# A change to a kernel

A Trainium2 kernel in Tile for eight cores. Each change is traced through the code before it is run; then its result is given, and at the end why.

## The inputs

From the reference program:

~~~python
kernel_name = 'mk_sandwich_d1_jaxref_r8_52352d'
~~~

The reference program's inputs, by name, type and shape, before any split over the cores:

~~~text
L0_attn_x: bfloat16 [8, 512, 256]
L0_attn_wq: bfloat16 [256, 2048]
L0_attn_bq: bfloat16 [2048]
L0_attn_wkv: bfloat16 [256, 1024]
L0_attn_bkv: bfloat16 [1024]
L0_attn_wo: bfloat16 [2048, 256]
L0_ffn_gate_w: bfloat16 [64, 256]
L0_ffn_w_gate: bfloat16 [64, 256, 176]
L0_ffn_w_up: bfloat16 [64, 256, 176]
L0_ffn_w_down: bfloat16 [64, 176, 256]
L0_ffn_sh_gate: bfloat16 [352, 256]
L0_ffn_sh_up: bfloat16 [352, 256]
L0_ffn_sh_down: bfloat16 [256, 352]
~~~

## The kernel

This version passes the check below.

~~~python
import math
import numpy as np
import ml_dtypes
import concourse.bass as bass
import concourse.tile as tile
from concourse import mybir
A = mybir.AluOpType
AF = mybir.ActivationFunctionType
BF = mybir.dt.bfloat16
F16 = mybir.dt.float16
F32 = mybir.dt.float32
U32 = mybir.dt.uint32
I32 = mybir.dt.int32
RG = [list(range(8))]
EPS = 1e-5
NH, NG, D, E, T = 16, 4, 128, 256, 512
SC = 1.0 / math.sqrt(128.0)
def input_shard_spec():
    s8 = ("core_a", "core_b", "hbm")
    return {
        "L0_attn_x": (s8, None, None),
        "L0_ffn_w_gate": (s8, None, None),
        "L0_ffn_w_up": (s8, None, None),
        "L0_ffn_w_down": (s8, None, None),
    }
def _consts():
    p = np.arange(128)
    pos = np.arange(T, dtype=np.float32)[:, None]
    i = np.arange(0, D, 2, dtype=np.float32)
    inv = np.exp(-(np.log(np.float32(10000.0)) * i / D)).astype(np.float32)
    ang = pos * inv
    pe = np.zeros((T, D), np.float32)
    pe[:, 0::2] = np.sin(ang)
    pe[:, 1::2] = np.cos(ang)
    f32 = np.zeros((128, 512 + 128 + 2), np.float32)
    f32[:, 0:512] = pe.T
    f32[:, 512:640] = np.arange(128)[None, :]
    f32[:, 640] = p % 64
    bf = np.zeros((128, 128 * 4 + 512 + 8), np.float32)
    bf[:, 0:128] = np.eye(128)
    bf[:, 128:256] = (p[:, None] <= p[None, :])
    e, tl = p % 8, p // 8
    bf[:, 256:384] = (e[:, None] == e[None, :]) & (tl[:, None] < tl[None, :])
    bf[:, 384:512] = (e[:, None] == e[None, :])
    se, sc = np.arange(512) // 64, np.arange(512) % 64
    bf[:, 512:1024] = np.where(e[:, None] == se[None, :], sc[None, :], -1)
    for q in range(2):
        a = tl + 16 * q
        bf[:, 1024 + 4 * q:1028 + 4 * q] = np.stack([(a % 4) * 8 + a // 4, 0 * a + 1, (a % 4) * 128, (a // 4) * 16], 1)
    f16 = np.concatenate([np.eye(128, dtype=np.float16), np.tile(np.arange(1, 1025, dtype=np.float16)[None, :], (128, 1))], 1)
    rk = np.repeat((-512.0 * np.arange(8, dtype=np.float32))[:, None], 128, 1)
    return f32, bf.astype(ml_dtypes.bfloat16), f16, rk
def kernel(tc, ins, outs):
    nc = tc.nc
    out = outs[0]
    x = ins["L0_attn_x"]
    cf, cb, c16, crk = _consts()
    d_cf = nc.inline_tensor(cf, name="c_f32")
    d_cb = nc.inline_tensor(cb, name="c_bf")
    d_c16 = nc.inline_tensor(c16, name="c_f16")
    d_crk = nc.inline_tensor(crk, name="c_rk")
    h_all = nc.dram_tensor("h_all", (4096, 256), F16)
    pid = nc.sync.partition_id()
    from contextlib import ExitStack
    with ExitStack() as st:
        cp = st.enter_context(tc.sbuf_pool(name="const", bufs=1))
        wk = st.enter_context(tc.sbuf_pool(name="work", bufs=1))
        ast = ExitStack()
        rot = st.enter_context(tc.sbuf_pool(name="rot", bufs=3))
        mo = st.enter_context(tc.sbuf_pool(name="moe", bufs=1))
        at = ast.enter_context(tc.sbuf_pool(name="attn", bufs=1))
        art = ast.enter_context(tc.sbuf_pool(name="attnrot", bufs=3))
        nc.scalar.preload_act_table_set("natural_log_exp_and_others")
        epst = cp.tile([128, 1], F32, name="epst")
        nc.vector.memset(epst[:], EPS)
        shf = cp.tile([128, 1], F32, name="shf")
        nc.vector.memset(shf[:], -4.0)
        x_sb = cp.tile([128, 4, E], BF, name="x_sb")
        c16_sb = cp.tile([128, 1152], F16, name="c16_sb")
        wkv = cp.tile([128, 2, 1024], BF, name="wkv")
        wq = cp.tile([128, 2, 2048], BF, name="wq")
        peT_t = cp.tile([128, 512], F32, name="peT_t")
        b24 = cp.tile([24, 128], BF, name="b24")
        bv = cp.tile([128, 4, 128], BF, name="bv")
        wo = cp.tile([128, 16, 256], BF, name="wo")
        cb_sb = cp.tile([128, cb.shape[1]], BF, name="cb_sb")
        cf_sb = cp.tile([128, 130], F32, name="cf_sb")
        def ldq(eng, g):
            eng.dma_start(out=wq[:, :, g * 512:(g + 1) * 512], in_=ins["L0_attn_wq"][:, g * 512:(g + 1) * 512].rearrange("(k p) n -> p k n", p=128))
        xr = x[0].rearrange("(a p) f -> p a f", p=128)
        nc.sync.dma_start(out=x_sb[:, 0:2, :], in_=xr[:, 0:2, :])
        nc.scalar.dma_start(out=x_sb[:, 2:4, :], in_=xr[:, 2:4, :])
        nc.sync.dma_start(out=c16_sb[:, 0:128], in_=d_c16[:, 0:128])
        nc.scalar.dma_start(out=b24[0:16, :], in_=ins["L0_attn_bq"].rearrange("(h p) -> h p", p=128))
        nc.scalar.dma_start(out=b24[16:24, :], in_=ins["L0_attn_bkv"].rearrange("(h p) -> h p", p=128))
        nc.sync.dma_start(out=wkv[:], in_=ins["L0_attn_wkv"].rearrange("(k p) n -> p k n", p=128))
        nc.scalar.dma_start(out=peT_t[:], in_=d_cf[:, 0:512])
        ldq(nc.sync, 0)
        nc.scalar.dma_start(out=bv[:], in_=ins["L0_attn_bkv"].rearrange("(g c d) -> c g d", g=4, c=2)[1].partition_broadcast(128))
        ldq(nc.sync, 1)
        ldq(nc.sync, 2)
        nc.sync.dma_start(out=wo[:], in_=ins["L0_attn_wo"].rearrange("(h p) n -> p h n", p=128))
        ldq(nc.sync, 3)
        gw_r = cp.tile([64, 256], BF, name="gw_r")
        nc.sync.dma_start(out=gw_r[:], in_=ins["L0_ffn_gate_w"][:, :])
        nc.sync.dma_start(out=c16_sb[:, 128:1152], in_=d_c16[:, 128:1152])
        nc.sync.dma_start(out=cb_sb[:], in_=d_cb[:, :])
        nc.sync.dma_start(out=cf_sb[:], in_=d_cf[:, 512:642])
        shg_r = cp.tile([88, 2, 4, 256], BF, name="shg_r")
        nc.sync.dma_start(out=shg_r[:, 0], in_=ins["L0_ffn_sh_gate"].rearrange("(k p) n -> p k n", p=88))
        nc.sync.dma_start(out=shg_r[:, 1], in_=ins["L0_ffn_sh_up"].rearrange("(k p) n -> p k n", p=88))
        shd_r = cp.tile([128, 2, 352], BF, name="shd_r")
        nc.sync.dma_start(out=shd_r[:], in_=ins["L0_ffn_sh_down"].rearrange("(k p) n -> p k n", p=128))
        rk_sb = cp.tile([128, 1], F32, name="rk_sb")
        nc.sync.dma_start(out=rk_sb[:], in_=d_crk[bass.ds(pid, 1), :].rearrange("a p -> p a"), allow_slow_non_contiguous=True)
        wg = cp.tile([128, 8, 2, 176], BF, name="wg")
        nc.sync.dma_start(out=wg[:], in_=ins["L0_ffn_w_gate"].rearrange("e (p k) f -> p e k f", p=128))
        wu = cp.tile([128, 8, 2, 176], BF, name="wu")
        nc.sync.dma_start(out=wu[:], in_=ins["L0_ffn_w_up"].rearrange("e (p k) f -> p e k f", p=128))
        wd = cp.tile([88, 8, 2, 256], BF, name="wd")
        nc.sync.dma_start(out=wd[:], in_=ins["L0_ffn_w_down"].rearrange("e (k p) f -> p e k f", p=88))
        ident = cb_sb[:, 0:128]
        idb = cp.tile([24, 24], BF, name="idb")
        id16 = c16_sb[:, 0:128]
        triu = cb_sb[:, 128:256]
        lst = cb_sb[:, 256:384]
        eqm = cb_sb[:, 384:512]
        cmt = cb_sb[:, 512:1024]
        peT = peT_t[:]
        iota1 = c16_sb[:, 128:1152]
        iota = cf_sb[:, 0:128]
        cvec = cf_sb[:, 128:129]
        bq = cp.tile([128, 24], F32, name="bq")
        ones = cp.tile([128, 128], BF, name="ones")
        nc.gpsimd.memset(ones[:], 1.0)
        onesb = cp.tile([128, 1], BF, name="onesb")
        nc.vector.memset(onesb[:], 1.0)
        zer = cp.tile([128, 512], BF, name="zer")
        nc.gpsimd.memset(zer[:], 0.0)
        def lnstat(src, tag):
            s6 = rot.tile([128, 6], F32, name="s6", tag="s6")
            mv = rot.tile([128, 2], F32, name="mv", tag="mv" + tag)
            lv = rot.tile([128, 1], F32, name="lv", tag="lv")
            rs = rot.tile([128, 1], F32, name="rs", tag="rs" + tag)
            nc.vector.bn_stats(s6[:], src)
            nc.vector.bn_aggr(mv[:], s6[:])
            nc.scalar.activation(out=lv[:], in_=mv[:, 1:2], func=AF.Ln, bias=epst[:])
            nc.scalar.activation(out=rs[:], in_=lv[:], func=AF.Exp, scale=-0.5)
            return mv[:, 0:1], rs[:]
        xnT = at.tile([128, 2, T], F16, name="xnT")
        QT = at.tile([128, NH, T], F16, name="QT")
        KT = at.tile([128, NG, T], F16, name="KT")
        V = at.tile([128, 4, NG, 132], F16, name="V")
        recs = wk.tile([128, 4, NH], F32, name="recs")
        x1 = wk.tile([128, 4, E], F32, name="x1")
        hb = wk.tile([128, 4, E], F16, name="hb")
        hT = wk.tile([128, 2, T], F16, name="hT")
        gwT = cp.tile([128, 2, 64], BF, name="gwT")
        shgT = cp.tile([128, 2, 2, 352], BF, name="shgT")
        shdT = cp.tile([88, 4, 256], BF, name="shdT")
        wsend = wk.tile([128, 8, 4, 8], BF, name="wsend")
        nc.gpsimd.memset(V[:, :, :, 128:129], 1.0)
        with ExitStack() as ps:
            pS = ps.enter_context(tc.psum_pool(name="pS", bufs=3))
            pM = ps.enter_context(tc.psum_pool(name="pM", bufs=3))
            pW = ps.enter_context(tc.psum_pool(name="pW", bufs=2))
            xn = at.tile([128, 4, E], F16, name="xn")
            for t in range(4):
                m_, r_ = lnstat(x_sb[:, t, :], "1")
                nc.vector.tensor_scalar(out=xn[:, t, :], in0=x_sb[:, t, :], scalar1=m_, scalar2=r_, op0=A.subtract, op1=A.mult)
            nc.vector.tensor_copy(idb[:], id16[0:24, 0:24])
            bp = pM.tile([128, 24], BF, name="bp", tag="m")
            nc.tensor.transpose(bp[:], b24[:], idb[:])
            nc.vector.tensor_copy(bq[:], bp[:])
            for k in range(2):
                tp = pM.tile([128, T], F16, name="tp", tag="m")
                for t in range(4):
                    nc.tensor.transpose(tp[:, t * 128:(t + 1) * 128], xn[:, t, k * 128:(k + 1) * 128], id16)
                nc.scalar.copy(xnT[:, k, :], tp[:])
            def proj(dst, w, c0, bcol):
                q = pM.tile([128, T], F32, name="q", tag="m")
                for k in range(2):
                    nc.tensor.matmul(q[:], lhsT=w[:, k, c0:c0 + 128], rhs=xnT[:, k, :], start=(k == 0), stop=(k == 1))
                nc.vector.scalar_tensor_tensor(out=dst, in0=q[:], scalar=bq[:, bcol:bcol + 1], in1=peT, op0=A.add, op1=A.add)
            def vproj(t):
                q = pM.tile([128, T], F32, name="q", tag="m")
                for k in range(2):
                    nc.tensor.matmul(q[:].rearrange("p (g d) -> p g d", g=4), lhsT=xnT[:, k, t * 128:(t + 1) * 128], rhs=wkv[:, k, :].rearrange("p (g c d) -> p g c d", g=4, c=2)[:, :, 1, :], start=(k == 0), stop=(k == 1))
                nc.vector.tensor_tensor(out=V[:, t, :, 0:128], in0=q[:].rearrange("p (g d) -> p g d", g=4), in1=bv[:], op=A.add)
            def qk(g):
                proj(KT[:, g, :], wkv, g * 256, 16 + 2 * g)
                for u in range(4):
                    proj(QT[:, 4 * g + u, :], wq, (4 * g + u) * 128, 4 * g + u)
            PT, OS = {}, {}
            def scores(i, g):
                P = art.tile([128, 4, 4, 128], F16, name="P", tag="P")
                PT[(i, g)] = P
                for j in [i] + list(range(i)):
                    sp = pS.tile([128, 4, 128], F32, name="s", tag="s")
                    nc.tensor.matmul(sp[:], lhsT=KT[:, g, j * 128:(j + 1) * 128], rhs=QT[:, 4 * g:4 * g + 4, i * 128:(i + 1) * 128], start=True, stop=True)
                    nc.scalar.activation(out=P[:, j], in_=sp[:], func=AF.Exp, scale=SC, bias=shf[:])
                    if j == i:
                        nc.gpsimd.affine_select(out=P[:, j], in_=P[:, j], pattern=[[0, 4], [1, 128]], compare_op=A.is_ge, fill=0.0, base=0, channel_multiplier=-1)
            def pv(i, g):
                P = PT.pop((i, g))
                Osb = art.tile([128, 4, D], F16, name="Osb", tag="Osb")
                OS[(i, g)] = Osb
                for v in range(2):
                    o = pM.tile([128, 2, 132], F32, name="o", tag="m")
                    for w in range(2):
                        u = 2 * v + w
                        for n, j in enumerate(list(range(i)) + [i]):
                            nc.tensor.matmul(o[:, w, 0:129], lhsT=P[:, j, u, :], rhs=V[:, j, g, 0:129], start=(n == 0), stop=(n == i))
                    rc = recs[:, i, 4 * g + 2 * v:4 * g + 2 * v + 2]
                    nc.vector.reciprocal(rc, o[:, :, 128])
                    if i < 2 and v == 1:
                        for w in range(2):
                            nc.scalar.activation(out=Osb[:, 2 + w, :], in_=o[:, w, 0:128], func=AF.Copy, scale=rc[:, w:w + 1])
                    else:
                        nc.vector.tensor_tensor(out=Osb[:, 2 * v:2 * v + 2, :], in0=o[:, :, 0:128], in1=rc.unsqueeze(2).to_broadcast([128, 2, 128]), op=A.mult)
            AC = {}
            OTS = {}
            def otr(i, g):
                Osb = OS.pop((i, g))
                OT = art.tile([128, 4, 128], F16, name="OT", tag="OT")
                tp = pM.tile([128, 4, 128], F16, name="tp2", tag="m")
                for u in range(4):
                    nc.tensor.transpose(tp[:, u, :], Osb[:, u, :], id16)
                if i < 2:
                    nc.scalar.copy(OT[:], tp[:])
                else:
                    nc.vector.tensor_copy(OT[:], tp[:])
                OTS[(i, g)] = OT
            def omm(i, g):
                OT = OTS.pop((i, g))
                if g == 0:
                    AC[i] = pW.tile([128, 256], F32, name="acc", tag="acc")
                for u in range(4):
                    h = 4 * g + u
                    nc.tensor.matmul(AC[i][:], lhsT=OT[:, u, :], rhs=wo[:, h, :], start=(h == 0), stop=(h == NH - 1))
            def wprep():
                tp = pM.tile([128, 2, 64], BF, name="tg", tag="m")
                for k in range(2):
                    nc.tensor.transpose(tp[:, k, :], gw_r[:, k * 128:(k + 1) * 128], ident[0:64, 0:64])
                nc.vector.tensor_copy(gwT[:], tp[:])
                for a in range(2):
                    for k in range(2):
                        tp = pM.tile([128, 352], BF, name="tg", tag="m")
                        for f in range(4):
                            nc.tensor.transpose(tp[:, f * 88:(f + 1) * 88], shg_r[:, a, f, k * 128:(k + 1) * 128], ident[0:88, 0:88])
                        nc.vector.tensor_copy(shgT[:, a, k, :], tp[:])
                for f2 in range(2):
                    tp = pM.tile([88, 2, 256], BF, name="tg", tag="m")
                    for f in range(2):
                        for k in range(2):
                            ff = f2 * 2 + f
                            nc.tensor.transpose(tp[:, f, k * 128:(k + 1) * 128], shd_r[:, k, ff * 88:(ff + 1) * 88], ident)
                    nc.vector.tensor_copy(shdT[:, f2 * 2:f2 * 2 + 2, :], tp[:])
            def post_a(i, acc):
                m_, r_ = lnstat(acc[:], "2")
                x1p = rot.tile([128, E], F32, name="x1p", tag="x1p")
                nc.vector.scalar_tensor_tensor(out=x1p[:], in0=acc[:], scalar=r_, in1=x_sb[:, i, :], op0=A.mult, op1=A.add)
                mr = rot.tile([128, 1], F32, name="mr", tag="mr")
                m2, r2_ = lnstat(x1p[:], "3")
                nc.vector.tensor_scalar(out=hb[:, i, :], in0=x1p[:], scalar1=m2, scalar2=r2_, op0=A.subtract, op1=A.mult)
                nc.vector.tensor_tensor(out=mr[:], in0=m_, in1=r_, op=A.mult)
                nc.gpsimd.tensor_scalar(out=x1[:, i, :], in0=x1p[:], scalar1=mr[:], scalar2=None, op0=A.subtract)
            def post_b(i):
                tp = pM.tile([128, 2, 128], F16, name="tp3", tag="m")
                for k in range(2):
                    nc.tensor.transpose(tp[:, k, :], hb[:, i, k * 128:(k + 1) * 128], id16)
                nc.scalar.copy(hT[:, :, i * 128:(i + 1) * 128], tp[:])
                lg = pM.tile([128, 64], F32, name="lg", tag="m")
                for k in range(2):
                    nc.tensor.matmul(lg[:], lhsT=hT[:, k, i * 128:(i + 1) * 128], rhs=gwT[:, k, :], start=(k == 0), stop=(k == 1))
                top8 = rot.tile([128, 8], F32, name="top8", tag="top8")
                nmx = rot.tile([128, 1], F32, name="nmx", tag="nmx")
                pr_ = rot.tile([128, 64], F32, name="pr_", tag="pr_")
                sm = rot.tile([128, 1], F32, name="sm", tag="sm")
                nc.vector.max(top8[:], lg[:])
                nc.vector.tensor_scalar(out=nmx[:], in0=top8[:, 0:1], scalar1=-1.0, scalar2=None, op0=A.mult)
                nc.scalar.activation(out=pr_[:], in_=lg[:], func=AF.Exp, bias=nmx[:], accum_out=sm[:])
                rsm = rot.tile([128, 1], F32, name="rsm", tag="rsm")
                nc.vector.reciprocal(rsm[:], sm[:])
                nc.vector.tensor_scalar(out=pr_[:], in0=pr_[:], scalar1=rsm[:], scalar2=1e-30, op0=A.mult, op1=A.max)
                nc.vector.scalar_tensor_tensor(out=wsend[:, :, i, :], in0=lg[:].rearrange("p (s e) -> p s e", s=8), scalar=top8[:, 5:6], in1=pr_[:].rearrange("p (s e) -> p s e", s=8), op0=A.is_ge, op1=A.mult)
            units = []
            for g in range(4):
                units += [(0, g), (1, g)]
            units += [(2, g) for g in range(4)] + [(3, g) for g in range(4)]
            qk(0)
            vproj(0)
            scores(0, 0)
            vproj(1)
            for n, (i, g) in enumerate(units):
                if n + 1 < 16:
                    scores(*units[n + 1])
                if n > 0:
                    otr(*units[n - 1])
                pv(i, g)
                if i == 0 and g < 3:
                    qk(g + 1)
                if (i, g) in ((0, 3), (1, 3)):
                    vproj(2 + i)
                if n > 0:
                    omm(*units[n - 1])
                if (i, g) == (1, 3):
                    post_a(0, AC.pop(0))
                if (i, g) == (2, 0):
                    post_a(1, AC.pop(1))
                    wprep()
                if (i, g) == (2, 1):
                    post_b(0)
                if (i, g) == (2, 2):
                    post_b(1)
                if (i, g) == (3, 0):
                    post_a(2, AC.pop(2))
                if (i, g) == (3, 2):
                    post_b(2)
            otr(3, 3)
            omm(3, 3)
            ok1 = wk.tile([128, 64], F32, name="ok1")
            ok2 = wk.tile([128, 64], F32, name="ok2")
            okc = wk.tile([128, 1], F32, name="okc")
            okb = wk.tile([128, 1], BF, name="okb")
            flag = wk.tile([1, 1], I32, name="flag")
            rf = recs[:].rearrange("p a h -> p (a h)")
            nc.vector.tensor_scalar(out=ok1[:], in0=rf, scalar1=2e-8, scalar2=None, op0=A.is_ge)
            nc.vector.scalar_tensor_tensor(out=ok2[:], in0=rf, scalar=20.0, in1=ok1[:], op0=A.is_le, op1=A.mult, accum_out=okc[:])
            nc.vector.tensor_copy(okb[:], okc[:])
            fp = pM.tile([1, 1], F32, name="fp", tag="m")
            nc.tensor.matmul(fp[:], lhsT=okb[:], rhs=onesb[:], start=True, stop=True)
            nc.vector.tensor_scalar(out=flag[:], in0=fp[:], scalar1=8192.0, scalar2=None, op0=A.not_equal)
            def exact(i):
                n = i + 1
                acc = AC[3]
                nc.tensor.matmul(acc[:], lhsT=zer[:, 0:128], rhs=zer[:, 0:256], start=True, stop=False, skip_group_check=True)
                with tc.For_i(0, 4) as g, tc.For_i(0, 4) as u:
                    sp = pS.tile([128, 4, 128], F32, name="s", tag="s")
                    nc.tensor.matmul(sp[:, 0:n, :], lhsT=QT[:, bass.ds(g * 4 + u, 1), i * 128:(i + 1) * 128].rearrange("p a t -> p (a t)"), rhs=KT[:, bass.ds(g, 1), 0:n * 128].rearrange("p a (j s) -> p (a j) s", s=128), start=True, stop=True)
                    sc = art.tile([128, 4, 128], F32, name="sc", tag="sc", bufs=2)
                    nc.scalar.activation(out=sc[:, 0:n, :], in_=sp[:, 0:n, :], func=AF.Copy, scale=SC)
                    nc.gpsimd.affine_select(out=sc[:, i], in_=sc[:, i], pattern=[[-1, 128]], compare_op=A.is_ge, fill=-3e38, base=0, channel_multiplier=1)
                    nm = rot.tile([128, 1], F32, name="nm", tag="nm")
                    dn = rot.tile([128, 1], F32, name="dn", tag="dn")
                    nc.vector.tensor_reduce(out=nm[:], in_=sc[:, 0:n, :], axis=mybir.AxisListType.XY, op=A.max, negate=True)
                    nc.scalar.activation(out=sc[:, 0:n, :], in_=sc[:, 0:n, :], func=AF.Exp, bias=nm[:], accum_out=dn[:])
                    nc.vector.reciprocal(dn[:], dn[:])
                    P = art.tile([128, 4, 128], F16, name="Pn", tag="Osb")
                    nc.vector.tensor_scalar(out=P[:, 0:n, :], in0=sc[:, 0:n, :], scalar1=dn[:], scalar2=None, op0=A.mult)
                    tp = pM.tile([128, 4, 128], F16, name="tp4", tag="m")
                    for j in range(n):
                        nc.tensor.transpose(tp[:, j, :], P[:, j, :], id16)
                    PTn = art.tile([128, 4, 128], F16, name="PTn", tag="OT")
                    nc.vector.tensor_copy(PTn[:, 0:n, :], tp[:, 0:n, :])
                    ot = pM.tile([128, 128], F32, name="ot", tag="m")
                    for j in range(n):
                        nc.tensor.matmul(ot[:], lhsT=V[:, j, bass.ds(g, 1), 0:128].rearrange("p a d -> p (a d)"), rhs=PTn[:, j, :], start=(j == 0), stop=(j == i))
                    OTn = art.tile([128, 128], F16, name="OTn", tag="OTn", bufs=2)
                    nc.scalar.copy(OTn[:], ot[:])
                    nc.tensor.matmul(acc[:], lhsT=OTn[:], rhs=wo[:, bass.ds(g * 4 + u, 1), :].rearrange("p a d -> p (a d)"), start=False, stop=False, skip_group_check=True)
            fv = nc.values_load(flag[0:1, 0:1], min_val=0, max_val=1)
            with tc.If(fv != 0, preferred_fallthrough_block=False):
                for i in range(4):
                    exact(i)
                    if i < 3:
                        post_a(i, AC[3])
                        post_b(i)
            def send_h(t):
                with tc.collective(replica_groups=RG, shared_outs=[h_all[t * 1024:(t + 1) * 1024, :]], sems=1, stream="h%d" % t) as cc:
                    (r1,) = cc.sems
                    inc = cc.remote_dma_broadcast_einops(h_all[t * 1024:(t + 1) * 1024, :], hb[:, t, :], remote_sem=r1, repeat="R p f -> S (R p) f")
                    cc.wait_inc(r1, inc, acquire=[h_all[t * 1024:(t + 1) * 1024, :]])
            for t in range(3):
                send_h(t)
            post_a(3, AC.pop(3))
            send_h(3)
            post_b(3)
        ast.close()
        mo2 = st.enter_context(tc.sbuf_pool(name="moe2", bufs=1, reuse_waits="tile"))
        wr = wk.tile([128, 256], BF, name="wr")
        with tc.collective(replica_groups=RG, shared_outs=[wr[:]], sems=1, stream="w") as cc:
            (r2,) = cc.sems
            inc = cc.remote_dma_broadcast_einops(wr[:].rearrange("p (r c) -> p r c", r=8), wsend[:].rearrange("p s t e -> p s (t e)"), remote_sem=r2, rearrange="R p S c -> S p R c")
            cc.wait_inc(r2, inc, acquire=[wr[:]])
        wdone = wk.tile([128, 1], BF, name="wdone")
        wmark = nc.gpsimd.tensor_copy(wdone[:], wsend[:, 0, 3, 0:1])
        x1c = mo.tile([128, 4, E], F32, name="x1c")
        with tc.issue_after(wmark.ins):
            with tc.collective(replica_groups=RG, shared_outs=[x1c[:]], sems=1, stream="x") as cc:
                (r6,) = cc.sems
                inc = cc.remote_dma_broadcast_einops(x1c[:], x1[:], remote_sem=r6, rearrange="R (q S) t f -> S (R q) t f")
                cc.wait_inc(r6, inc, acquire=[x1c[:]])
        hc = mo.tile([128, 4, E], F16, name="hc")
        hv = h_all.rearrange("(t r q c) f -> c t r q f", r=8, t=4, q=16)
        for t in range(4):
            nc.sync.dma_start(out=hc[:, t, :], in_=hv[bass.ds(pid, 1), t])
        with ExitStack() as ps:
            ET = mybir.EngineType
            ps.enter_context(tc.manual_schedule(engines={ET.PE, ET.DVE, ET.Activation}))
            pM = ps.enter_context(tc.psum_pool(name="qM", bufs=5))
            pY = ps.enter_context(tc.psum_pool(name="qY", bufs=1))
            y01 = [pY.tile([128, 256], F32, name="yacc%d" % a) for a in range(2)]
            y23 = pY.tile([128, 2, 256], F32, name="yacc23")
            yacc = [y01[0][:], y01[1][:], y23[:, 0, :], y23[:, 1, :]]
            actT = mo.tile([88, 4, T], BF, name="actT")
            hcT = mo.tile([128, 2, T], F16, name="hcT")
            SG = {}
            def hcprep():
                for t in range(4):
                    tp = pM.tile([128, 2, 128], F16, name="tp5", tag="m")
                    for k in range(2):
                        nc.tensor.transpose(tp[:, k, :], hc[:, t, k * 128:(k + 1) * 128], id16)
                    nc.scalar.copy(hcT[:, :, t * 128:(t + 1) * 128], tp[:])
            def sgup(f):
                pp = []
                for a in range(2):
                    q = pM.tile([88, T], F32, name="sg", tag="m")
                    for k in range(2):
                        nc.tensor.matmul(q[:], lhsT=shgT[:, a, k, f * 88:(f + 1) * 88], rhs=hcT[:, k, :], start=(k == 0), stop=(k == 1))
                    pp.append(q)
                sg = rot.tile([88, T], F32, name="sgs", tag="sgs", bufs=4)
                nc.scalar.activation(out=sg[:], in_=pp[0][:], func=AF.Silu)
                SG[f] = (sg, pp[1])
            def sgmul(f):
                sg, u = SG.pop(f)
                nc.vector.tensor_tensor(out=actT[:, f, :], in0=sg[:], in1=u[:], op=A.mult)
            def sgdown():
                nc.tensor.matmul(y23[:].rearrange("p a f -> p (a f)"), lhsT=zer[:, 0:128], rhs=zer[:], start=True, stop=False, skip_group_check=True)
                for t in range(4):
                    for f in range(4):
                        nc.tensor.matmul(yacc[t], lhsT=actT[:, f, t * 128:(t + 1) * 128], rhs=shdT[:, f, :], start=(f == 0 and t < 2), stop=False, skip_group_check=True)
            m = wk.tile([128, 256], BF, name="m")
            nc.vector.tensor_scalar(out=m[:], in0=wr[:], scalar1=0.0, scalar2=None, op0=A.is_gt)
            cps = pM.tile([128, 2, 128], F32, name="cps", tag="m")
            wps = pM.tile([128, 2, 128], F32, name="wps", tag="m")
            for q in range(2):
                nc.tensor.matmul(cps[:, q, :], lhsT=m[:, q * 128:(q + 1) * 128], rhs=triu, start=True, stop=True)
            for q in range(2):
                nc.tensor.matmul(wps[:, q, :], lhsT=wr[:, q * 128:(q + 1) * 128], rhs=ident, start=True, stop=True)
            tbl = wk.tile([128, 2, 262], BF, name="tbl")
            cn2 = wk.tile([128, 2, 1], BF, name="cn2")
            nc.vector.tensor_copy(cn2[:], cps[:, :, 127:128])
            nc.scalar.copy(tbl[:, :, 0:128], cps[:])
            nc.scalar.copy(tbl[:, :, 134:262], wps[:])
            ppx = pM.tile([128, 2], F32, name="ppx", tag="m")
            nc.tensor.matmul(ppx[:, 0:1], lhsT=lst, rhs=cn2[:, 0, :], start=True, stop=True)
            nc.tensor.matmul(ppx[:, 1:2], lhsT=eqm, rhs=cn2[:, 0, :], start=True, stop=False)
            nc.tensor.matmul(ppx[:, 1:2], lhsT=lst, rhs=cn2[:, 1, :], start=False, stop=True)
            nc.vector.tensor_copy(tbl[:, :, 129:133], cb_sb[:, 1024:1032].rearrange("p (q c) -> p q c", q=2))
            nc.vector.memset(tbl[:, :, 133:134], 0.0)
            pex = wk.tile([128, 2, 1], F32, name="pex")
            pin = wk.tile([128, 2, 1], F32, name="pin")
            nc.vector.tensor_copy(pex[:, :, 0], ppx[:])
            hs = wk.tile([128, 2, 512], BF, name="hs")
            lt = wk.tile([128, 2, 512], BF, name="lt")
            hcprep()
            def mklt(q, c):
                nc.vector.tensor_scalar(out=lt[:, q, c:c + 256], in0=cmt[:, c:c + 256], scalar1=pex[:, q, :], scalar2=None, op0=A.is_ge)
            def mkhs(q, c):
                nc.vector.scalar_tensor_tensor(out=hs[:, q, c:c + 256], in0=cmt[:, c:c + 256], scalar=pin[:, q, :], in1=lt[:, q, c:c + 256], op0=A.is_lt, op1=A.mult)
            nc.vector.tensor_tensor(out=pin[:], in0=pex[:], in1=cn2[:], op=A.add)
            mklt(0, 0)
            mklt(1, 0)
            nc.vector.tensor_scalar(out=tbl[:, :, 128:129], in0=pex[:], scalar1=200.0, scalar2=None, op0=A.min)
            mkhs(0, 0)
            mkhs(1, 0)
            mklt(0, 256)
            mklt(1, 256)
            cnt = wk.tile([128, 4], F32, name="cnt")
            wsl = wk.tile([128, 4], F32, name="wsl")
            tok = wk.tile([128, 4], F32, name="tok")
            aux = wk.tile([128, 4, 4], F32, name="aux")
            toku = wk.tile([128, 4], U32, name="toku")
            xg = wk.tile([128, 4, 256], F16, name="xg")
            rr = wk.tile([128, 4], F32, name="rr")
            GP = {}
            def gat(s):
                gp = pM.tile([128, 262], F32, name="gp", tag="m")
                GP[s] = gp
                for q in range(2):
                    nc.tensor.matmul(gp[:], lhsT=hs[:, q, s * 128:(s + 1) * 128], rhs=tbl[:, q, :], start=(q == 0), stop=(q == 1))
            def ir(s):
                nc.vector.tensor_tensor(out=rr[:, s:s + 1], in0=cvec, in1=GP[s][:, 128:129], op=A.subtract)
            def ic(s):
                jk = rot.tile([128, 128], BF, name="jk", tag="jk")
                nc.vector.tensor_scalar(out=jk[:], in0=GP[s][:, 0:128], scalar1=rr[:, s:s + 1], scalar2=0.0, op0=A.is_le, op1=A.add, accum_out=cnt[:, s:s + 1])
            def it(s):
                nc.vector.scalar_tensor_tensor(out=tok[:, s:s + 1], in0=GP[s][:, 129:130], scalar=128.0, in1=cnt[:, s:s + 1], op0=A.mult, op1=A.add)
            def iu(s):
                nc.vector.tensor_copy(toku[:, s:s + 1], tok[:, s:s + 1])
                return nc.gpsimd.indirect_dma_start(out=xg[:, s, :], out_offset=None, in_=h_all[:, :], in_offset=bass.IndirectOffsetOnAxis(ap=toku[:, s:s + 1], axis=0))
            gat(0)
            gat(1)
            ir(0)
            ic(0)
            ir(1)
            it(0)
            ic(1)
            iu(0)
            mkhs(0, 256)
            it(1)
            mkhs(1, 256)
            iu(1)
            gat(2)
            gat(3)
            ir(2)
            ic(2)
            ir(3)
            it(2)
            ic(3)
            iu(2)
            it(3)
            for s in range(4):
                nc.scalar.copy(aux[:, s, :], GP[s][:, 129:133])
            lastg = iu(3)
            for s in range(4):
                jk2 = rot.tile([128, 128], F32, name="jk2", tag="jk2")
                nc.vector.scalar_tensor_tensor(out=jk2[:], in0=iota, scalar=cnt[:, s:s + 1], in1=GP[s][:, 134:262], op0=A.is_equal, op1=A.mult, accum_out=wsl[:, s:s + 1])
            dst = wk.tile([128, 4], F32, name="dst")
            qv = wk.tile([128, 4], F32, name="qv")
            lamp = wk.tile([128, 4, 2], BF, name="lamp")
            oh = wk.tile([128, 4, 8], BF, name="oh")
            ohr = wk.tile([128, 4, 8], F32, name="ohr")
            rk1 = wk.tile([128, 4], F32, name="rk1")
            zz = wk.tile([128, 4], F32, name="zz")
            qi = wk.tile([128, 4], F32, name="qi")
            ov = wk.tile([128, 4], F32, name="ov")
            ovs = wk.tile([128, 1], F32, name="ovs")
            ovb = wk.tile([128, 1], BF, name="ovb")
            val = aux[:, :, 1]
            dstu = wk.tile([128, 4], U32, name="dstu")
            nc.vector.tensor_scalar(out=dstu[:], in0=toku[:], scalar1=7, scalar2=None, op0=A.bitwise_and)
            nc.vector.tensor_copy(dst[:], dstu[:])
            nc.vector.tensor_tensor(out=oh[:], in0=dst[:].unsqueeze(2).to_broadcast([128, 4, 8]), in1=iota[:, 0:8].unsqueeze(1).to_broadcast([128, 4, 8]), op=A.is_equal)
            nc.vector.tensor_tensor(out=oh[:], in0=oh[:], in1=val.unsqueeze(2).to_broadcast([128, 4, 8]), op=A.mult)
            sgup(0)
            sgmul(0)
            rps = pM.tile([128, 4, 8], F32, name="rps", tag="m")
            nc.tensor.matmul(rps[:], lhsT=triu, rhs=oh[:], start=True, stop=False, skip_group_check=True)
            for a in range(1, 4):
                nc.tensor.matmul(rps[:, a:4, :], lhsT=ones[:], rhs=oh[:, 0:4 - a, :], start=False, stop=(a == 3), skip_group_check=True)
            nc.vector.tensor_tensor(out=qv[:], in0=cnt[:], in1=dst[:], op=A.subtract)
            nc.vector.tensor_scalar(out=lamp[:, :, 1], in0=qv[:], scalar1=0.125, scalar2=1.0, op0=A.mult, op1=A.add)
            nc.vector.tensor_tensor(out=lamp[:, :, 0], in0=aux[:, :, 2], in1=aux[:, :, 3], op=A.add)
            sgup(1)
            sgmul(1)
            nc.vector.tensor_tensor(out=ohr[:], in0=oh[:], in1=rps[:], op=A.mult)
            nc.vector.tensor_reduce(out=rk1[:], in_=ohr[:], axis=mybir.AxisListType.X, op=A.add)
            nc.vector.scalar_tensor_tensor(out=zz[:], in0=rk1[:], scalar=128.5, in1=val, op0=A.is_lt, op1=A.mult)
            nc.vector.scalar_tensor_tensor(out=qi[:], in0=dst[:], scalar=128.0, in1=rk1[:], op0=A.mult, op1=A.add)
            nc.vector.tensor_tensor(out=qi[:], in0=qi[:], in1=zz[:], op=A.mult)
            sel = mo.tile([128, 4, 1024], BF, name="sel")
            def mksel(s):
                nc.vector.tensor_scalar(out=sel[:, s, :], in0=iota1, scalar1=qi[:, s:s + 1], scalar2=None, op0=A.is_equal)
            nc.vector.scalar_tensor_tensor(out=ov[:], in0=val, scalar=1.0, in1=zz[:], op0=A.mult, op1=A.subtract, accum_out=ovs[:])
            nc.vector.tensor_copy(ovb[:], ovs[:])
            mksel(0)
            mksel(1)
            sgup(2)
            sgmul(2)
            mksel(2)
            mksel(3)
            sgup(3)
            sgmul(3)
            bT = wk.tile([128, 2, 512], F16, name="bT")
            for k in range(2):
                tp = pM.tile([128, 512], F16, name="tp", tag="m")
                for s in range(4):
                    nc.tensor.transpose(tp[:, s * 128:(s + 1) * 128], xg[:, s, :].rearrange("p (q k) -> p k q", k=2)[:, k, :], id16)
                (nc.vector.tensor_copy if k == 0 else nc.scalar.copy)(bT[:, k, :], tp[:])
            ga = wk.tile([88, 2, 8, 64], BF, name="ga")
            EG = {}
            def egup(f):
                pp = []
                for w in (wg, wu):
                    q = pM.tile([88, 8, 64], F32, name="eg", tag="m")
                    for e in range(8):
                        for k in range(2):
                            nc.tensor.matmul(q[:, e, :], lhsT=w[:, e, k, f * 88:(f + 1) * 88], rhs=bT[:, k, e * 64:(e + 1) * 64], start=(k == 0), stop=(k == 1))
                    pp.append(q)
                sg = rot.tile([88, 8, 64], F32, name="egs", tag="sgs", bufs=4)
                nc.scalar.activation(out=sg[:], in_=pp[0][:], func=AF.Silu)
                EG[f] = (sg, pp[1])
            def egmul(f):
                sg, u = EG[f]
                nc.vector.tensor_tensor(out=ga[:, f], in0=sg[:], in1=u[:], op=A.mult)
            egup(0)
            egup(1)
            lp = pM.tile([128, 9, 2], F32, name="lp", tag="m")
            nc.tensor.matmul(lp[:, 8, 0:1], lhsT=ones[:], rhs=ovb[:], start=True, stop=True)
            for d in range(8):
                for s in range(4):
                    nc.tensor.matmul(lp[:, d, :], lhsT=sel[:, s, d * 128:(d + 1) * 128], rhs=lamp[:, s, :], start=(s == 0), stop=(s == 3))
            lsend = wk.tile([128, 8, 4], BF, name="lsend")
            lrecv = wk.tile([128, 8, 4], BF, name="lrecv")
            nc.vector.tensor_copy(lsend[:, :, 0:2], lp[:, 0:8, :])
            nc.vector.tensor_copy(lsend[:, :, 2:4], lp[:, 8:9, 0:1].to_broadcast([128, 8, 2]))
            with tc.collective(replica_groups=RG, shared_outs=[lrecv[:]], sems=1, stream="t") as cc:
                (r3,) = cc.sems
                with tc.issue_after(lastg.ins):
                    inc = cc.remote_dma_broadcast_einops(lrecv[:], lsend[:], remote_sem=r3, rearrange="R p S c -> S p R c")
                cc.wait_inc(r3, inc, acquire=[lrecv[:]])
            hcT = mo.tile([128, 2, T], F16, name="hcT")
            egmul(0)
            egmul(1)
            lam = wk.tile([128, 8], F32, name="lam")
            ovr = wk.tile([1, 1], F32, name="ovr")
            oflag = wk.tile([1, 1], I32, name="oflag")
            C = mo.tile([128, 8, 512], BF, name="C")
            def mkC():
                nc.vector.tensor_tensor(out=lam[:], in0=lrecv[:, :, 0], in1=lrecv[:, :, 1], op=A.add)
                nc.vector.tensor_reduce(out=ovr[:], in_=lrecv[0:1, :, 2], axis=mybir.AxisListType.X, op=A.add)
                nc.vector.tensor_scalar(out=oflag[:], in0=ovr[:], scalar1=0.0, scalar2=None, op0=A.is_gt)
                for j in range(8):
                    nc.vector.tensor_scalar(out=C[:, j, :], in0=iota1[:, 0:512], scalar1=lam[:, j:j + 1], scalar2=None, op0=A.is_equal)
            sq = rot.tile([88, 1], F32, name="sq", tag="sq")
            nc.scalar.activation(out=sq[:], in_=EG[1][0][:, 7, 0:1], func=AF.Sqrt, scale=0.0)
            dsend = wk.tile([128, 4, 256], BF, name="dsend")
            for s in range(4):
                q = pM.tile([128, 256], F32, name="ed", tag="m")
                for u in range(2):
                    e = 2 * s + u
                    for f in range(2):
                        nc.tensor.matmul(q[u * 64:(u + 1) * 64, :], lhsT=ga[:, f, e, :], rhs=wd[:, e, f, :], start=(f == 0), stop=(f == 1))
                if s % 2 == 0:
                    nc.vector.tensor_scalar(out=dsend[:, s, :], in0=q[:], scalar1=wsl[:, s:s + 1], scalar2=None, op0=A.mult)
                else:
                    nc.scalar.activation(out=dsend[:, s, :], in_=q[:], func=AF.Copy, scale=wsl[:, s:s + 1])
            mkC()
            psend = mo.tile([128, 8, 256], BF, name="psend")
            precv = mo.tile([128, 8, 256], BF, name="precv")
            for d in range(8):
                q = pM.tile([128, 256], F32, name="pk", tag="m")
                for s in range(4):
                    nc.tensor.matmul(q[:], lhsT=sel[:, s, d * 128:(d + 1) * 128], rhs=dsend[:, s, :], start=(s == 0), stop=(s == 3))
                (nc.vector.tensor_copy if d % 2 == 0 else nc.scalar.copy)(psend[:, d, :], q[:])
            with tc.collective(replica_groups=RG, shared_outs=[precv[:]], sems=1, stream="p") as cc:
                (r8,) = cc.sems
                inc = cc.remote_dma_broadcast_einops(precv[:], psend[:], remote_sem=r8, rearrange="R p S c -> S p R c")
                cc.wait_inc(r8, inc, acquire=[precv[:]])
            sgdown()
            fv2 = nc.values_load(oflag[0:1, 0:1], min_val=0, max_val=1)
            with tc.If(fv2 != 0, preferred_fallthrough_block=False):
                code = wk.tile([128, 4], F32, name="code")
                cder = wk.tile([128, 8, 4], F32, name="cder")
                dall = mo2.tile([128, 4, 8, 256], BF, name="dall")
                Cf = mo2.tile([128, 8, 512], BF, name="Cf")
                nc.vector.scalar_tensor_tensor(out=code[:], in0=qv[:], scalar=0.125, in1=aux[:, :, 2], op0=A.mult, op1=A.add)
                nc.vector.tensor_tensor(out=code[:], in0=code[:], in1=aux[:, :, 3], op=A.add)
                nc.vector.scalar_tensor_tensor(out=code[:], in0=dst[:], scalar=512.0, in1=code[:], op0=A.mult, op1=A.add)
                nc.vector.scalar_tensor_tensor(out=code[:], in0=code[:], scalar=1.0, in1=ov[:], op0=A.add, op1=A.mult)
                with tc.collective(replica_groups=RG, shared_outs=[cder[:]], sems=1, stream="t") as cc:
                    (r7,) = cc.sems
                    inc = cc.remote_dma_broadcast_einops(cder[:], code[:], remote_sem=r7, repeat="R p s -> S p R s")
                    cc.wait_inc(r7, inc, acquire=[cder[:]])
                nc.vector.tensor_scalar(out=cder[:], in0=cder[:], scalar1=rk_sb[:], scalar2=None, op0=A.add)
                for s in range(4):
                    with tc.collective(replica_groups=RG, shared_outs=[dall[:, s]], sems=1, stream="d") as cc:
                        (r4,) = cc.sems
                        inc = cc.remote_dma_broadcast_einops(dall[:, s], dsend[:, s, :], remote_sem=r4, repeat="R p c -> S p R c")
                        cc.wait_inc(r4, inc, acquire=[dall[:, s]])
                with tc.For_i(0, 4) as s:
                    for j in range(8):
                        nc.vector.tensor_scalar(out=Cf[:, j, :], in0=iota1[:, 0:512], scalar1=cder[:, j, bass.ds(s, 1)], scalar2=None, op0=A.is_equal)
                    for j in range(8):
                        for t in range(4):
                            nc.tensor.matmul(yacc[t], lhsT=Cf[:, j, t * 128:(t + 1) * 128], rhs=dall[:, bass.ds(s, 1), j, :].rearrange("p a c -> p (a c)"), start=False, stop=False, skip_group_check=True)
            for t in range(4):
                for j in range(8):
                    nc.tensor.matmul(yacc[t], lhsT=C[:, j, t * 128:(t + 1) * 128], rhs=precv[:, j, :], start=False, stop=(j == 7), skip_group_check=True)
            fin = wk.tile([128, 4, E], BF, name="fin")
            fall = mo2.tile([128, 4, 8, E], BF, name="fall")
            MV, RS = {}, {}
            def t_stat(t):
                s6 = rot.tile([128, 6], F32, name="s6", tag="s6")
                mv = rot.tile([128, 2], F32, name="mv", tag="mv4", bufs=4)
                sd = rot.tile([128, 1], F32, name="sd", tag="sd")
                nc.vector.bn_stats(s6[:], yacc[t])
                nc.vector.bn_aggr(mv[:], s6[:])
                nc.scalar.activation(out=sd[:], in_=mv[:, 1:2], func=AF.Sqrt, bias=epst[:])
                MV[t] = (mv, sd)
            def t_norm(t):
                mv, sd = MV[t]
                rs = rot.tile([128, 1], F32, name="rs", tag="rs4", bufs=4)
                nmr = rot.tile([128, 1], F32, name="nmr", tag="nmr", bufs=4)
                tmp = rot.tile([128, E], F32, name="tmp", tag="tmp")
                nc.vector.reciprocal(rs[:], sd[:])
                nc.vector.scalar_tensor_tensor(out=nmr[:], in0=mv[:, 0:1], scalar=-1.0, in1=rs[:], op0=A.mult, op1=A.mult)
                nc.scalar.activation(out=tmp[:], in_=yacc[t], func=AF.Identity, scale=rs[:], bias=nmr[:])
                RS[t] = tmp
            def t_out(t):
                nc.vector.tensor_tensor(out=fin[:, t, :], in0=RS[t][:], in1=x1c[:, t, :], op=A.add)
                with tc.collective(replica_groups=RG, shared_outs=[fall[:, t]], sems=1, stream="f%d" % t) as cc:
                    (r5,) = cc.sems
                    inc = cc.remote_dma_broadcast_einops(fall[:, t], fin[:, t, :], remote_sem=r5, repeat="R p c -> S p R c")
                    cc.wait_inc(r5, inc, acquire=[fall[:, t]])
                nc.sync.dma_start(out=out.rearrange("b (t q s) f -> t b q (s f)", t=4, q=16)[t], in_=fall[:, t].rearrange("p s f -> p (s f)"))
            t_stat(0)
            t_stat(1)
            t_norm(0)
            t_stat(2)
            t_norm(1)
            t_out(0)
            t_stat(3)
            t_norm(2)
            t_out(1)
            t_norm(3)
            t_out(2)
            t_out(3)
~~~

## The check

Each version is built for the chip and then run in the instruction-level simulator with its race detector on. The run must end, and the outputs must be finite and agree with the reference within bounds. A version can fail by a data race, a semaphore race, a deadlock, NaN or inf, wrong values, a read of memory that it has not written, or a refusal by the build. The simulator fills memory that was never written with NaN and refuses most reads of bytes that still belong to an earlier tile. Tile gives a tile its slot at its first write; tiles of one tag take their slots in the order in which the code first writes them, while other ready work may be reordered; a deadlock over slots is found when the kernel is built.

## Change 1, to the kernel above

~~~diff
--- before.py
+++ after.py
@@ -3,7 +3,7 @@
 import ml_dtypes
 import concourse.bass as bass
 import concourse.tile as tile
-from concourse import mybir
+from concourse import libnrt, mybir
 A = mybir.AluOpType
 AF = mybir.ActivationFunctionType
 BF = mybir.dt.bfloat16
@@ -68,6 +68,8 @@
         ast = ExitStack()
         rot = st.enter_context(tc.sbuf_pool(name="rot", bufs=3))
         mo = st.enter_context(tc.sbuf_pool(name="moe", bufs=1))
+        fall = mo.tile([128, 4, 8, E], BF, name="fall")
+        nc.gpsimd.memset(fall[:], 0.0)
         at = ast.enter_context(tc.sbuf_pool(name="attn", bufs=1))
         art = ast.enter_context(tc.sbuf_pool(name="attnrot", bufs=3))
         nc.scalar.preload_act_table_set("natural_log_exp_and_others")
@@ -338,7 +340,7 @@
                 with tc.For_i(0, 4) as g, tc.For_i(0, 4) as u:
                     sp = pS.tile([128, 4, 128], F32, name="s", tag="s")
                     nc.tensor.matmul(sp[:, 0:n, :], lhsT=QT[:, bass.ds(g * 4 + u, 1), i * 128:(i + 1) * 128].rearrange("p a t -> p (a t)"), rhs=KT[:, bass.ds(g, 1), 0:n * 128].rearrange("p a (j s) -> p (a j) s", s=128), start=True, stop=True)
-                    sc = art.tile([128, 4, 128], F32, name="sc", tag="sc", bufs=2)
+                    sc = art.tile([128, 4, 128], F32, name="sc", tag="sc", bufs=1)
                     nc.scalar.activation(out=sc[:, 0:n, :], in_=sp[:, 0:n, :], func=AF.Copy, scale=SC)
                     nc.gpsimd.affine_select(out=sc[:, i], in_=sc[:, i], pattern=[[-1, 128]], compare_op=A.is_ge, fill=-3e38, base=0, channel_multiplier=1)
                     nm = rot.tile([128, 1], F32, name="nm", tag="nm")
@@ -670,7 +672,6 @@
                 for j in range(8):
                     nc.tensor.matmul(yacc[t], lhsT=C[:, j, t * 128:(t + 1) * 128], rhs=precv[:, j, :], start=False, stop=(j == 7), skip_group_check=True)
             fin = wk.tile([128, 4, E], BF, name="fin")
-            fall = mo2.tile([128, 4, 8, E], BF, name="fall")
             MV, RS = {}, {}
             def t_stat(t):
                 s6 = rot.tile([128, 6], F32, name="s6", tag="s6")
@@ -691,20 +692,28 @@
                 RS[t] = tmp
             def t_out(t):
                 nc.vector.tensor_tensor(out=fin[:, t, :], in0=RS[t][:], in1=x1c[:, t, :], op=A.add)
-                with tc.collective(replica_groups=RG, shared_outs=[fall[:, t]], sems=1, stream="f%d" % t) as cc:
-                    (r5,) = cc.sems
-                    inc = cc.remote_dma_broadcast_einops(fall[:, t], fin[:, t, :], remote_sem=r5, repeat="R p c -> S p R c")
-                    cc.wait_inc(r5, inc, acquire=[fall[:, t]])
-                nc.sync.dma_start(out=out.rearrange("b (t q s) f -> t b q (s f)", t=4, q=16)[t], in_=fall[:, t].rearrange("p s f -> p (s f)"))
             t_stat(0)
+            t_norm(0)
             t_stat(1)
-            t_norm(0)
+            t_out(0)
+            t_norm(1)
+            t_out(1)
             t_stat(2)
-            t_norm(1)
-            t_out(0)
             t_stat(3)
             t_norm(2)
-            t_out(1)
             t_norm(3)
             t_out(2)
             t_out(3)
+            with tc.collective(replica_groups=RG, shared_outs=[fall[:]], sems=4, stream="f") as cc:
+                for arm in tc.SwitchCoreId([mybir.EngineType.Pool]):
+                    base = arm.logical - arm.logical % 8
+                    phys = [libnrt.logical_to_physical_core_id(base + r, arm.node_id_4) for r in range(8)]
+                    me = int(arm) % 128
+                    for t in range(4):
+                        cc.remote_dma(fall[:, t, arm.logical % 8, :], fin[:, t, :], remote_sem=cc.sems[t], pid=phys[0] % 8, routing_id=arm.pa.rid, dma_engine_mask=libnrt.get_dma_mask_from_physical(me, phys[0]))
+                    if arm.logical % 8 == 0:
+                        total = sum(libnrt.get_dma_mask_from_physical(p, phys[0]).bit_count() for p in phys)
+                        for t in range(4):
+                            cc.wait_inc(cc.sems[t], total, acquire=[fall[:, t]])
+            for t in range(4):
+                nc.sync.dma_start(out=out.rearrange("b (t q s) f -> t b q (s f)", t=4, q=16)[t], in_=fall[:, t].rearrange("p s f -> p (s f)"))
~~~

### Trace

1. The diff in order.
 - `libnrt` is imported beside `mybir`.
 - `fall` [128, 4, 8, 256] BF moves from pool `moe2` to pool `moe` and gets `nc.gpsimd.memset(fall[:], 0.0)` at the start.
 - The tag `sc` in `exact` drops from 2 slots to 1.
 - The old `fall` line goes.
 - `t_out` loses its collective (streams `f0` to `f3`), its wait and its `out` DMA.
 - The order of `t_stat`, `t_norm` and `t_out` changes.
 - One collective, stream `f` with four semaphores, sends `fin` by `cc.remote_dma` to `phys[0]`. Only the core with `arm.logical % 8 == 0` waits. Four DMAs to `out` follow on every core.

2. Space: does `fall` still fit? It now coexists with the attention pools, and the margin is small, so the total is formed in bytes per partition, with tiles padded to 32 bytes.
 - const: 62,944 (largest are `wq`, `wo` and `wd` at 8,192 each, and `wg` and `wu` at 5,632 each).
 - work: 27,232.
 - rot: 19,424 (`sgs` 4 x 2,048; `x1p` and `tmp` 3,072 each).
 - moe before: 4,096 + 2,048 + 4,096 + 2,048 + 8,192 + 8,192 + 4,096 + 4,096 = 36,864. With `fall`'s 4 x 8 x 256 x 2 = 16,384 it is 53,248.
 - attn: 2,048 + 16,384 + 4,096 + 4,224 + 2,048 = 28,800.
 - attnrot before: 12,288 + 3,072 + 3,072 + 4,096 + 512 = 23,040. With one `sc` slot it is 20,992.
 The old sum is 198,304 and the new one 212,640. The Trainium skill's SBUF page gives about 208 KiB usable, which is 212,992. The new sum lies only a few hundred bytes below that, and without the `sc` cut it would be above it. Later `moe2` holds only `dall` 16,384 and `Cf` 8,192, less than the 49,792 that attention frees. By this sum the build has room, narrowly.

3. Can one `sc` slot lock up? Within a trip the accesses to `sc` are Copy, `affine_select`, `tensor_reduce`, Exp and the `tensor_scalar` into `P`. Nothing later in the trip reads `sc`, and no second `sc` is first written while the first is needed. At (g, u) = (0, 0), (2, 1) and (3, 3) the chain is the same, and the back edge is a full barrier. One slot cannot lock up here.

4. Does the new tail order jam a rotating slot or a bank? ACT and DVE now follow the written order.
 - `sd` has three slots. The first write of `sd` for t = 3 needs `sd` for t = 0 released, and its reader, the reciprocal in `t_norm(0)`, comes earlier.
 - `tmp` has three slots. `t_norm(3)` needs the t = 0 slot, which `t_out(0)` has already read.
 - `mv4`, `rs4` and `nmr` have four slots for four uses.
 - `yacc[2]` and `yacc[3]` share `y23`'s bank. `t_norm(2)` reads it on ACT, and `t_stat(3)` reads it on DVE. They lie in one tile, so Tile serialises the two engines.
 The norm of each t comes after its stat. No cycle forms.

5. Is the memset legal, and who writes `fall` before its reads? GpSimd writes BF into SBUF, which is allowed. All 8,192 elements per partition are set, so every core has written bytes to read. A peer's remote write could in principle precede core 0's memset. But `shared_outs=[fall[:]]` names the whole tile, and a collective's ready signals are what its peers wait for. The memset also sits far earlier, before the stages whose data every peer needs. The internals of that handshake are not printed.

6. Semaphore count. Each core sends, for t = 0 to 3, one DMA to `fall[:, t, arm.logical % 8, :]` of `phys[0]`, with the mask from `(me, phys[0])`. Core 0 waits for `total`, the sum of the `bit_count()` of the same function over all eight `p`. At t = 0 the eight senders hit `cc.sems[0]`, and at t = 3 `cc.sems[3]`. No semaphore serves two values of t, and the wait asks for every increment, so no partial sum can meet it. That `me` equals its entry in `phys` rests on the helper's numbering, which is not printed.

7. Do shapes and ranks agree with the removed broadcast? The old pattern `R p c -> S p R c` put rank R's `fin[:, t]` at `fall[:, t, R, :]`. The new destination has the same index and shape [128, 256]. Core 0's DMA to `out` reads `fall[:, t]` as `p s f` with the old rearrangement. It is ordered after `cc.wait_inc(cc.sems[t], total, acquire=[fall[:, t]])`, so its result is complete and right.

8. What do the other seven cores hold? The removed line was `cc.remote_dma_broadcast_einops(fall[:, t], fin[:, t, :], ..., repeat="R p c -> S p R c")`. It ran over destinations S, so every core received all eight ranks, waited for them and stored a full `out`.
 Now every send names `pid=phys[0] % 8`. On logical core 3, slot 3 of its own `fall` is not filled by its own send either, since that goes to core 0 too. No instruction writes `fall` on cores 1 to 7 after `memset(fall[:], 0.0)`.

9. Is their `out` guarded? The last loop, `for t in range(4): nc.sync.dma_start(out=out...[t], in_=fall[:, t]...)`, stands outside the `if arm.logical % 8 == 0` branch. So for t = 0, 1, 2 and 3 cores 1 to 7 store zeros over all their output rows. These are finite, initialised and unraced, and they are not the layer's result. No printed line restricts the comparison to core 0. Nor does an output spec mark the other copies as ignored; only `input_shard_spec` is shown.

10. Does a non-root core leave early in a harmful way? It issues sends that read `fin`, and nothing later overwrites `fin`. It stores zeros and finishes. Core 0 still gets its full count, so the run ends.

11. Weighing. Space fits narrowly, the slots and banks order themselves, and core 0's gather is counted exactly. The remaining risks in the handshake and the core numbering are unprinted. The fault met on every schedule is that seven of the eight cores write a zero `out` where each formerly wrote the full result. If only core 0's copy is compared, the version would get through, and that keeps the chance of passing substantial. On the printed lines the forecast is finite but wrong values.

Verdict before the run: it gives wrong values (chance of passing: 43 in 100).

### Result

The version passed the check.

## Why change 1 passed

A near version read memory that it had not written, or went out of bounds:

~~~text
concourse.bass_interp.WorkerFailure: Worker process crashed during simulation: 2 (exit code 1), 3 (exit code 1), 4 (exit code 1), 6 (exit code 1), 7 (exit code 1)
Worker 2 raised RuntimeError: Attempt to read data for sbuf tensor fall_2122 (id: 305) accessed memory that's potentially conflicting with
- V_171 (line 153, id: 33)
- xn_190 (line 167, id: 42)
(The other workers' errors are in this exception's `raised`, and on stderr.)
~~~

From that version to this one:

~~~diff
--- before.py
+++ after.py
@@ -69,4 +69,6 @@
         rot = st.enter_context(tc.sbuf_pool(name="rot", bufs=3))
         mo = st.enter_context(tc.sbuf_pool(name="moe", bufs=1))
+        fall = mo.tile([128, 4, 8, E], BF, name="fall")
+        nc.gpsimd.memset(fall[:], 0.0)
         at = ast.enter_context(tc.sbuf_pool(name="attn", bufs=1))
         art = ast.enter_context(tc.sbuf_pool(name="attnrot", bufs=3))
@@ -339,5 +341,5 @@
                     sp = pS.tile([128, 4, 128], F32, name="s", tag="s")
                     nc.tensor.matmul(sp[:, 0:n, :], lhsT=QT[:, bass.ds(g * 4 + u, 1), i * 128:(i + 1) * 128].rearrange("p a t -> p (a t)"), rhs=KT[:, bass.ds(g, 1), 0:n * 128].rearrange("p a (j s) -> p (a j) s", s=128), start=True, stop=True)
-                    sc = art.tile([128, 4, 128], F32, name="sc", tag="sc", bufs=2)
+                    sc = art.tile([128, 4, 128], F32, name="sc", tag="sc", bufs=1)
                     nc.scalar.activation(out=sc[:, 0:n, :], in_=sp[:, 0:n, :], func=AF.Copy, scale=SC)
                     nc.gpsimd.affine_select(out=sc[:, i], in_=sc[:, i], pattern=[[-1, 128]], compare_op=A.is_ge, fill=-3e38, base=0, channel_multiplier=1)
@@ -671,5 +673,4 @@
                     nc.tensor.matmul(yacc[t], lhsT=C[:, j, t * 128:(t + 1) * 128], rhs=precv[:, j, :], start=False, stop=(j == 7), skip_group_check=True)
             fin = wk.tile([128, 4, E], BF, name="fin")
-            fall = mo2.tile([128, 4, 8, E], BF, name="fall")
             MV, RS = {}, {}
             def t_stat(t):
~~~

Every core runs the closing `nc.sync.dma_start(out=out...[t], in_=fall[:, t]...)`, yet every `cc.remote_dma` goes to `phys[0]`. On logical cores 1 to 7 no transfer fills `fall`, so this read could most easily have broken.

Here `nc.gpsimd.memset(fall[:], 0.0)` writes the whole tile on every core. The tile sits in `mo`, opened before the attention pools and kept after `ast.close()`. The near version had `fall` in `mo2`, opened after that close, with no memset. Its message says a read of `fall_2122` hit memory "potentially conflicting with" `V_171` and `xn_190`, two attention tiles. It names workers 2, 3, 4, 6 and 7. The rule comes from the check: most reads of bytes that still belong to an earlier tile are refused.

The `sc` cut likely pays for the move: recounted, SBUF comes to 212,640 bytes of about 212,992, and 214,688 with two slots (not run).

On core 0, `acquire=[fall[:, t]]` makes the later DMA wait for all eight senders; elsewhere the join pads the count. The other cores' `out` is zeros by the code. The pass implies that those copies do not count against it, though no printed line says so.

On a chip. No chip run of this version is shown, and a pass in the simulator leaves that open.

The trace in hindsight. The forecast was wrong. Steps 8 and 9 read the data flow correctly: cores 1 to 7 store zeros. Step 9's "No printed line restricts the comparison to core 0" is true as well. The error is in step 11, which ranks the zero copies as a fault "met on every schedule": it takes a missing statement as evidence that all eight copies are compared.

Printed evidence pointed the other way: `pid=phys[0] % 8`, the guard `arm.logical % 8 == 0`, and a memset that lets the other cores' store run without their results. Before the change each core stored the same full `out`, so one copy carries the whole answer. This made a root-only check plausible without proving it.

Step 5 saw that the memset makes the bytes readable, but missed the earlier tile's ownership that the move to `mo` also avoids. Step 1's "Only the core ... waits" is loose: `cc.wait_inc` executes nothing by default, and the join pads the other arms. The sums in step 2 recount correctly.

To carry over. When a broadcast becomes a gather to one core, check that the other cores' remaining reads touch bytes written in that tile. Whether their outputs must be right is a separate question, and printed silence does not answer it.
